# A change to a kernel

A Trainium2 kernel in raw Bass. Each change is traced through the code before it is run; then its result is given, and at the end why.

## The inputs

From the reference program:

~~~python
kernel_name = 'mk_dlrm_tower_d1_rec_r8_325c94'
~~~

The reference program's inputs, by name, type and shape:

~~~text
dense_ctx: float32 [2048, 16]
ids: int32 [2048, 40]
tbl_0: float32 [12500, 64]
tbl_1: float32 [1250, 64]
tbl_2: float32 [1250, 64]
tbl_3: float32 [125000, 64]
tbl_4: float32 [1250, 64]
tbl_5: float32 [12500, 64]
tbl_6: float32 [125000, 64]
tbl_7: float32 [1000, 64]
tbl_8: float32 [1000, 64]
tbl_9: float32 [125000, 64]
tbl_10: float32 [12500, 64]
tbl_11: float32 [1250, 64]
tbl_12: float32 [12500, 64]
tbl_13: float32 [1250, 64]
tbl_14: float32 [1000, 64]
tbl_15: float32 [1250, 64]
tbl_16: float32 [1250, 64]
tbl_17: float32 [1250, 64]
tbl_18: float32 [1250, 64]
tbl_19: float32 [1250, 64]
tbl_20: float32 [1000, 64]
tbl_21: float32 [1000, 64]
tbl_22: float32 [1250, 64]
tbl_23: float32 [1000, 64]
tbl_24: float32 [1250, 64]
tbl_25: float32 [12500, 64]
tbl_26: float32 [12500, 64]
tbl_27: float32 [1250, 64]
tbl_28: float32 [1250, 64]
tbl_29: float32 [12500, 64]
tbl_30: float32 [1250, 64]
tbl_31: float32 [1000, 64]
tbl_32: float32 [1000, 64]
tbl_33: float32 [1000, 64]
tbl_34: float32 [1000, 64]
tbl_35: float32 [1250, 64]
tbl_36: float32 [1250, 64]
tbl_37: float32 [1000, 64]
tbl_38: float32 [1000, 64]
tbl_39: float32 [1250, 64]
W_top1: float32 [796, 512]
b_top1: float32 [512]
W_top2: float32 [512, 256]
b_top2: float32 [256]
W_top3: float32 [256, 1]
L0_rec_W: float32 [780, 64, 64]
~~~

## The kernel

This version passes the check below.

~~~python
import concourse.bass as bass
import concourse.mybir as mybir
import numpy as np
from contextlib import ExitStack
B, F, D, DENSE = 2048, 40, 64, 16
N1, N2 = 512, 256
P128 = 128
SIZES = (512, 512, 512, 512)
GROUPS = len(SIZES)
GB = max(SIZES)
FIRST_ROW = [sum(SIZES[:_g]) for _g in range(GROUPS)]
TILES = [_s // P128 for _s in SIZES]
PAIRS = F // 2
JP = 4
J0 = PAIRS - JP
B_ROWS = 8
B_PAIRS = 2 * B_ROWS * 2 * JP
def row_items(k):
    last = J0 if k < B_ROWS else PAIRS
    out = [("b", k)] if k < B_ROWS else []
    out += [("a", k, jp) for jp in range(last - 1, k, -1)]
    return out + ([("d", k)] if k % 2 == 0 else [])
def group_units(g):
    out, owed = [], []
    for k in reversed(range(PAIRS)):
        items = row_items(k)
        if items and items[0][0] == "b":
            owed += [("b", k, t) for t in range(TILES[g])]
            items = items[1:]
        for n, item in enumerate(items):
            out.append(item)
            if owed and (n % 2 or k == 0):
                out.append(owed.pop(0))
    return out[:-6] + owed + out[-6:]
GROUP_UNITS = [group_units(_g) for _g in range(GROUPS)]
U0 = [sum(len(_u) for _u in GROUP_UNITS[:_g]) for _g in range(GROUPS + 1)]
UNITS = [(_g, _u) for _g in range(GROUPS) for _u in GROUP_UNITS[_g]]
TOTAL = len(UNITS)
A_AT = [_n for _n in range(TOTAL) if UNITS[_n][1][0] != "b"]
B_AT = [_n for _n in range(TOTAL) if UNITS[_n][1][0] == "b"]
A_INDEX = {_n: _a for _a, _n in enumerate(A_AT)}
B_INDEX = {_n: _b for _b, _n in enumerate(B_AT)}
A_ITEMS = [_u for _u in GROUP_UNITS[0] if _u[0] != "b"]
QUADS = len(A_ITEMS) // 2
PART = 32
PART_ENDS = (QUADS - 2 * PART, QUADS - PART, QUADS)
ZT = 2 * len(PART_ENDS) + 1
H2 = ZT - 3
DENSE_AT = ((24, 0), (56, 8))
B0 = [sum(B_ROWS * _t for _t in TILES[:_g]) for _g in range(GROUPS + 1)]
def z_part(q):
    part = sum(q >= end for end in PART_ENDS)
    return part, q - (PART_ENDS[part - 1] if part else 0)
def z_place(block, half):
    part, at = z_part(block // 4)
    return 32 * (block % 4) + at, 2 * part + half
def unit_pairs(item):
    k = item[1]
    if item[0] == "d":
        return [(0, 1, 2 * k, 2 * k + 1, False), (1, 0, 2 * k + 2, 2 * k + 3, True)]
    return [(b, h, 2 * k + b, 2 * item[2] + h, False) for b in range(2) for h in range(2)]
U_SLOTS, P_SLOTS, PB_SLOTS, STAGE_SLOTS = 3, 8, 2, 5
LAG = 3
MLP_STEPS = N1 // P128 + N2 // P128 + 1
W_COLS, WB_COLS = 2 * D, 2 * JP * D
CHUNK, W_SLOTS = 10 * W_COLS, 3
def w_layout():
    at, place = 0, {}
    for unit in GROUP_UNITS[0]:
        item = unit[:2] if unit[0] == "b" else unit
        if item in place:
            continue
        cols = WB_COLS if item[0] == "b" else W_COLS
        if at % CHUNK + cols > CHUNK:
            at += CHUNK - at % CHUNK
        place[item] = at
        at += cols
    return place, -(-at // CHUNK)
W_AT, W_LOADS = w_layout()
def w_of(n):
    g, unit = UNITS[n]
    at = W_AT[unit[:2] if unit[0] == "b" else unit]
    return g * W_LOADS + at // CHUNK, at % CHUNK
W_LAST = {}
for _n in range(TOTAL):
    W_LAST[w_of(_n)[0]] = _n
FIRST_USE = {}
for _n in range(TOTAL):
    _g, _u = UNITS[_n]
    FIRST_USE.setdefault((_g, _u[1]), _n)
    if _u[0] != "b":
        FIRST_USE.setdefault((_g, _u[2] if _u[0] == "a" else _u[1] + 1), _n)
def gathers(m):
    return 2 * TILES[m // PAIRS]
def stage_index(m):
    g, r = divmod(m, PAIRS)
    return g * (PAIRS - JP) + r - JP
def ring_count(m):
    g, r = divmod(m, PAIRS)
    if r < JP:
        return sum(gathers(x * PAIRS + r) for x in range(g + 1))
    return sum(gathers(x) for x in range(m + 1)
               if x % PAIRS >= JP and (stage_index(m) - stage_index(x)) % STAGE_SLOTS == 0)
RAMP_UNITS, PAIR_LEAD = 112, 8
def pace(m):
    return RAMP_UNITS + (m - PAIRS) * (TOTAL // GROUPS) // PAIRS
def gather_after(m, i):
    if m < PAIRS:
        return 0
    return pace(m) + (pace(m + 1) - pace(m)) * i // gathers(m)
def tr_at(m):
    g, r = divmod(m, PAIRS)
    first = FIRST_USE[g, PAIRS - 1 - r]
    if g == 0:
        return first - 0.5 + 0.01 * r if r < 9 else min(first - 4.5, 6.4 * m - 16)
    return min(pace(m) + PAIR_LEAD + 10.3, first - 1.5 + 0.01 * r)
def red_at(q):
    return min(A_AT[2 * q + 1] + LAG + 0.1, TOTAL - 0.4 + 0.0001 * q)
def ztr_at(g):
    return B_AT[B0[g + 1] - 1] + 5.2
def mlp_at(g, m):
    at = red_at((g + 1) * QUADS - 1)
    return at + 0.01 * (m + 1) if g == GROUPS - 1 else int(at) + (m + 1 + (m >= 4) + (m == 6)) * 4 + 0.6
def pe_order():
    steps = [(tr_at(m), ("tr", *divmod(m, PAIRS))) for m in range(GROUPS * PAIRS)]
    steps += [(n, ("main", UNITS[n][0], n)) for n in range(TOTAL)]
    steps += [(red_at(q), ("red", *divmod(q, QUADS))) for q in range(GROUPS * QUADS)]
    steps += [(ztr_at(g), ("ztr", g, 0)) for g in range(GROUPS)]
    steps += [(mlp_at(g, m), ("mlp", g, m)) for g in range(GROUPS) for m in range(MLP_STEPS)]
    return [s for _, s in sorted(steps, key=lambda x: x[0])]
PE_STEPS = pe_order()
U_USES = [s for s in PE_STEPS if s[0] != "red"]
U_AT = {s: k for k, s in enumerate(U_USES)}
def act_order():
    steps = [(tr_at(m) + 0.00001, ("v", *divmod(m, PAIRS))) for m in range(GROUPS * PAIRS)]
    steps += [(red_at(g * QUADS + end - 1) + 0.00001, ("z", g, p)) for g in range(GROUPS)
              for p, end in enumerate(PART_ENDS)]
    steps += [(ztr_at(g) + 0.00001, ("zb", g, 0)) for g in range(GROUPS)]
    steps += [(mlp_at(g, m) + 0.00001, ("mlp", g, m)) for g in range(GROUPS) for m in range(MLP_STEPS)]
    return [s for _, s in sorted(steps, key=lambda x: x[0])]
ACT_STEPS = act_order()
Z_STEPS = [s for s in ACT_STEPS if s[0] in ("z", "zb")]
Z_COUNT = {s: n + 1 for n, s in enumerate(Z_STEPS)}
def z_tiles(step):
    return (ZT - 1,) if step[0] == "zb" else (2 * step[2], 2 * step[2] + 1)
def build(nc, ids, tables, dense_t, w_units, w1, b1, w2, b2, w3, y):
    fp32, i32 = mybir.dt.float32, mybir.dt.int32
    ALU = mybir.AluOpType
    ACT = mybir.ActivationFunctionType
    AX = mybir.AxisListType
    ctx = ExitStack()
    with ctx:
        def sb(name, shape, dt=fp32):
            return ctx.enter_context(nc.sbuf_tensor(name, shape, dt))
        def sem(name):
            return ctx.enter_context(nc.semaphore(name))
        V = sb("V", [P128, 2, PAIRS, GB])
        VN = sb("VN", [P128, 2, GB // P128, WB_COLS])
        wf = sb("wf", [P128, W_SLOTS, CHUNK])
        P = sb("P", [P128, P_SLOTS, 2, GB])
        PB = sb("PB", [P128, PB_SLOTS, 2, WB_COLS])
        zB = sb("zB", [P128, GB // P128, B_PAIRS])
        z = sb("z", [P128, ZT, GB])
        w1s = sb("w1s", [P128, ZT, N1])
        w2s = sb("w2s", [P128, N1 // P128, N2])
        w3s = sb("w3s", [P128, N2 // P128])
        b1s = sb("b1s", [P128, N1 // P128])
        b2s = sb("b2s", [P128, N2 // P128])
        h1 = sb("h1", [P128, N1 // P128, GB])
        stage = sb("stage", [P128, STAGE_SLOTS, GB // P128, P128])
        idx = sb("idx", [P128, B // P128, F], i32)
        ident = sb("ident", [P128, P128])
        sel = sb("sel", [P128, 63])
        Ups = ctx.enter_context(nc.psum_tensor("Ups", [P128, U_SLOTS, 2, 512], fp32))
        Zps = ctx.enter_context(nc.psum_tensor("Zps", [P128, 2, 512], fp32))
        idx_loaded = sem("idx_loaded")
        consts_loaded = sem("consts_loaded")
        ident_zeroed = sem("ident_zeroed")
        ident_ready = sem("ident_ready")
        sel_zeroed = sem("sel_zeroed")
        sel_ready = sem("sel_ready")
        gathered = [sem(f"gathered{n}") for n in range(STAGE_SLOTS)]
        natural = [sem(f"natural{n}") for n in range(JP)]
        wf_loaded = [sem(f"wf_loaded{n}") for n in range(W_SLOTS)]
        dense_loaded = sem("dense_loaded")
        tr_done = sem("tr_done")
        main_done = sem("main_done")
        red_done = sem("red_done")
        ztr_done = sem("ztr_done")
        mlp_done = sem("mlp_done")
        mul_done = sem("mul_done")
        b_done = sem("b_done")
        v_done = sem("v_done")
        z_done = sem("z_done")
        mlp_out = sem("mlp_out")
        y_written = sem("y_written")
        block = ctx.enter_context(nc.Block())
        def wait(eng, s, value):
            if value > 0:
                eng.wait_ge(s, value)
        def natural_rows(m, t):
            g, r = divmod(m, PAIRS)
            if r < JP:
                at = P128 * (JP - 1 - r)
                return VN[:, g % 2, t, at:at + P128]
            return stage[:, stage_index(m) % STAGE_SLOTS, t, :]
        def landed(m):
            r = m % PAIRS
            return natural[r] if r < JP else gathered[stage_index(m) % STAGE_SLOTS]
        @block.sync
        def _(sp):
            sp.dma_start(idx[:, :, :], ids).then_inc(idx_loaded, 16)
            for c in range(GROUPS * W_LOADS):
                if c == W_SLOTS:
                    for dst, src in (
                        (w1s[:, :, :], w1),
                        (w2s[:, :, :], w2.rearrange("(k p) n -> p k n", p=P128)),
                        (w3s[:, :], w3),
                        (b1s[:, :], b1),
                        (b2s[:, :], b2),
                    ):
                        sp.dma_start(dst, src).then_inc(consts_loaded, 16)
                if c >= W_SLOTS:
                    sp.wait_ge(main_done, W_LAST[c - W_SLOTS] + 1)
                x = c % W_LOADS
                sp.dma_start(wf[:, c % W_SLOTS, :], w_units[:, x * CHUNK:(x + 1) * CHUNK]
                             ).then_inc(wf_loaded[c % W_SLOTS], 16)
            sp.wait_ge(y_written, 16 * GROUPS)
        @block.gpsimd
        def _(pool):
            pool.memset(ident[:, :], 0.0).then_inc(ident_zeroed, 1)
            pool.wait_ge(ident_zeroed, 1)
            pool.affine_select(out=ident[:, :], in_=ident[:, :], compare_op=ALU.not_equal, fill=1.0, base=0,
                               pattern=[[-1, P128]], channel_multiplier=1).then_inc(ident_ready, 1)
            pool.wait_ge(idx_loaded, 16)
            for m in range(GROUPS * PAIRS):
                g, r = divmod(m, PAIRS)
                if r == 0 and g > 1:
                    pool.wait_ge(mul_done, U0[g - 1])
                if r >= JP and stage_index(m) >= STAGE_SLOTS:
                    before = stage_index(m) - STAGE_SLOTS
                    pool.wait_ge(tr_done, before // (PAIRS - JP) * PAIRS + before % (PAIRS - JP) + JP + 1)
                for t in range(TILES[g]):
                    for f in range(2):
                        wait(pool, mul_done, gather_after(m, 2 * t + f))
                        field = 2 * (PAIRS - 1 - r) + f
                        pool.indirect_dma_start(
                            out=natural_rows(m, t)[:, D * f:D * f + D], out_offset=None, in_=tables[field][:, :],
                            in_offset=bass.IndirectOffsetOnAxis(
                                ap=idx[:, FIRST_ROW[g] // P128 + t, field:field + 1], axis=0),
                        ).then_inc(landed(m), 16)
        @block.scalar
        def _(act):
            for step in ACT_STEPS:
                kind, g, x = step
                rows = SIZES[g]
                if kind == "v":
                    slot = U_AT[("tr", g, x)] % U_SLOTS
                    act.wait_ge(tr_done, g * PAIRS + x + 1)
                    if g > 1:
                        act.wait_ge(mul_done, U0[g - 1])
                    act.copy(V[:, g % 2, PAIRS - 1 - x, :rows], Ups[:, slot, 0, :rows]).then_inc(v_done, 1)
                elif kind == "z":
                    act.wait_ge(red_done, g * QUADS + PART_ENDS[x])
                    if g:
                        act.wait_ge(mlp_done, (g - 1) * MLP_STEPS + 4)
                    if g and 2 * x == H2:
                        act.wait_ge(y_written, 16 * g)
                    act.copy(z[:, 2 * x:2 * x + 2, :rows], Zps[:, :, :rows]).then_inc(z_done, 1)
                    if x == 0:
                        act.wait_ge(z_done, Z_COUNT[step])
                        for at, n in DENSE_AT:
                            act.dma_start(z[at:at + 8, 0, :rows], dense_t[n:n + 8, FIRST_ROW[g]:FIRST_ROW[g] + rows]
                                          ).then_inc(dense_loaded, 16)
                elif kind == "zb":
                    slot = U_AT[("ztr", g, 0)] % U_SLOTS
                    act.wait_ge(ztr_done, g + 1)
                    if g:
                        act.wait_ge(mlp_done, (g - 1) * MLP_STEPS + 4)
                    act.copy(z[:, ZT - 1, :rows], Ups[:, slot, 0, :rows]).then_inc(z_done, 1)
                else:
                    slot = U_AT[("mlp", g, x)] % U_SLOTS
                    out = Ups[:, slot, 0, :rows]
                    if g == 0 and x == 0:
                        act.wait_ge(consts_loaded, 16 * 5)
                    act.wait_ge(mlp_done, g * MLP_STEPS + x + 1)
                    if x < 4:
                        act.activation(h1[:, x, :rows], out, ACT.Relu, bias=b1s[:, x:x + 1]).then_inc(mlp_out, 1)
                    elif x < 6:
                        act.activation(z[:, H2 + x - 4, :rows], out, ACT.Relu, bias=b2s[:, x - 4:x - 3]
                                       ).then_inc(mlp_out, 1)
                    else:
                        act.copy(z[0:1, H2, :rows], out[0:1, :]).then_inc(mlp_out, 1)
                        act.wait_ge(mlp_out, (g + 1) * MLP_STEPS)
                        act.dma_start(y[FIRST_ROW[g]:FIRST_ROW[g] + rows, :].rearrange("n o -> o n"), z[0:1, H2, :rows]
                                      ).then_inc(y_written, 16)
        @block.vector
        def _(dve):
            dve.memset(sel[:, :], 0.0).then_inc(sel_zeroed, 1)
            dve.wait_ge(sel_zeroed, 1)
            dve.memset(sel[:, 31:32], 1.0).then_inc(sel_ready, 1)
            def row_sums(n):
                g, (_, k, t) = UNITS[n]
                i = B_INDEX[n]
                at = 4 * JP * (B_ROWS - 1 - k)
                dve.wait_ge(mul_done, n + 1)
                wait(dve, ztr_done, g)
                dve.tensor_reduce(zB[:, t, at:at + 4 * JP],
                                  PB[:, i % PB_SLOTS, :, :].rearrange("p b (j e) -> p (b j) e", e=D), AX.X, ALU.add
                                  ).then_inc(b_done, 1)
            owed = None
            for n in range(TOTAL):
                g, unit = UNITS[n]
                rows, slot, k = SIZES[g], U_AT[("main", g, n)] % U_SLOTS, unit[1]
                dve.wait_ge(main_done, n + 1)
                if unit[0] == "b":
                    wait(dve, b_done, B_INDEX[n] - PB_SLOTS + 1)
                    v = VN[:, g % 2, unit[2]:unit[2] + 1, :].to_broadcast([P128, 2, WB_COLS])
                    dve.tensor_tensor(PB[:, B_INDEX[n] % PB_SLOTS, :, :], Ups[:, slot, :, :], v, ALU.mult
                                      ).then_inc(mul_done, 1)
                else:
                    if unit[0] == "d":
                        v = V[:, g % 2, k:k + 2, :rows]
                    else:
                        v = V[:, g % 2, unit[2]:unit[2] + 1, :rows].to_broadcast([P128, 2, rows])
                    wait(dve, red_done, (A_INDEX[n] - P_SLOTS) // 2 + 1)
                    dve.tensor_tensor(P[:, A_INDEX[n] % P_SLOTS, :, :rows], Ups[:, slot, :, :rows], v, ALU.mult
                                      ).then_inc(mul_done, 1)
                if owed is not None:
                    row_sums(owed)
                owed = n if unit[0] == "b" else None
        @block.tensor
        def _(pe):
            pe.wait_ge(ident_ready, 1)
            pe.wait_ge(sel_ready, 1)
            def wait_slot(step):
                at = U_AT[step] - U_SLOTS
                if at < 0:
                    return
                kind, g, x = U_USES[at]
                if kind == "main":
                    pe.wait_ge(mul_done, x + 1)
                elif kind == "tr":
                    pe.wait_ge(v_done, g * PAIRS + x + 1)
                elif kind == "ztr":
                    pe.wait_ge(z_done, Z_COUNT[("zb", g, 0)])
                else:
                    pe.wait_ge(mlp_out, g * MLP_STEPS + x + 1)
            for step in PE_STEPS:
                kind, g, x = step
                size = SIZES[g]
                if kind != "red":
                    wait_slot(step)
                    slot = U_AT[step] % U_SLOTS
                if kind == "tr":
                    m = g * PAIRS + x
                    pe.wait_ge(landed(m), 16 * ring_count(m))
                    for t in range(TILES[g]):
                        last = pe.transpose(Ups[:, slot, 0, P128 * t:P128 * (t + 1)], natural_rows(m, t), ident[:, :])
                    last.then_inc(tr_done, 1)
                elif kind == "main":
                    unit = UNITS[x][1]
                    k = unit[1]
                    c, at = w_of(x)
                    pe.wait_ge(wf_loaded[c % W_SLOTS], 16 * (c // W_SLOTS + 1))
                    pe.wait_ge(v_done, g * PAIRS + PAIRS - k)
                    for strip in range(4):
                        out = slice(32 * strip, 32 * strip + 32)
                        for b in range(2):
                            rows = slice(D * b, D * b + D)
                            if unit[0] == "b":
                                r0 = P128 * unit[2] + 32 * strip
                                last = pe.matmul(Ups[out, slot, b, :], V[rows, g % 2, k, r0:r0 + 32],
                                                 wf[rows, c % W_SLOTS, at:at + WB_COLS], start=True, stop=True)
                            else:
                                field = k + 1 if unit[0] == "d" and b else k
                                last = pe.matmul(Ups[out, slot, b, :size],
                                                 wf[rows, c % W_SLOTS, at + 32 * strip:at + 32 * strip + 32],
                                                 V[rows, g % 2, field, :size], start=True, stop=True)
                    last.then_inc(main_done, 1)
                elif kind == "red":
                    part, at = z_part(x)
                    second = A_AT[2 * (g * QUADS + x) + 1]
                    pe.wait_ge(mul_done, second + 1)
                    if at == 0:
                        copied = ("z", g, part - 1) if part else ("z", g - 1, len(PART_ENDS) - 1)
                        wait(pe, z_done, Z_COUNT.get(copied, 0))
                    for strip in range(4):
                        a = 2 * (g * QUADS + x) + strip // 2
                        out = slice(32 * strip, 32 * strip + 32)
                        for h in range(2):
                            rows = slice(D * h, D * h + D)
                            last = pe.matmul(Zps[out, h, :size], sel[rows, 31 - at:63 - at],
                                             P[rows, a % P_SLOTS, strip % 2, :size],
                                             start=at == 0, stop=x + 1 == PART_ENDS[part])
                    last.then_inc(red_done, 1)
                elif kind == "ztr":
                    pe.wait_ge(b_done, B0[g + 1])
                    for t in range(TILES[g]):
                        last = pe.transpose(Ups[:, slot, 0, P128 * t:P128 * (t + 1)], zB[:, t, :], ident[:, :])
                    last.then_inc(ztr_done, 1)
                elif x < 4:
                    if x == 0:
                        pe.wait_ge(consts_loaded, 16 * 5)
                        pe.wait_ge(dense_loaded, 16 * len(DENSE_AT) * (g + 1))
                    ready = [s for s in Z_STEPS if s[1] == g]
                    tiles = [(s, k) for s in ready for k in z_tiles(s)]
                    for n, (s, k) in enumerate(tiles):
                        if x == 0:
                            pe.wait_ge(z_done, Z_COUNT[s])
                        last = pe.matmul(Ups[:, slot, 0, :size], w1s[:, k, P128 * x:P128 * (x + 1)], z[:, k, :size],
                                         start=n == 0, stop=n == ZT - 1)
                    last.then_inc(mlp_done, 1)
                elif x < 6:
                    for k in range(4):
                        if x == 4:
                            pe.wait_ge(mlp_out, g * MLP_STEPS + k + 1)
                        last = pe.matmul(Ups[:, slot, 0, :size], w2s[:, k, P128 * (x - 4):P128 * (x - 3)],
                                         h1[:, k, :size], start=k == 0, stop=k == 3)
                    last.then_inc(mlp_done, 1)
                else:
                    for k in range(2):
                        pe.wait_ge(mlp_out, g * MLP_STEPS + 5 + k)
                        last = pe.matmul(Ups[0:1, slot, 0, :size], w3s[:, k:k + 1], z[:, H2 + k, :size],
                                         start=k == 0, stop=k == 1)
                    last.then_inc(mlp_done, 1)
def kernel(**inputs):
    import concourse.bacc as bacc
    from concourse.bass_utils import run_bass_kernel_spmd
    W = np.asarray(inputs["L0_rec_W"])
    W1 = np.asarray(inputs["W_top1"])
    first = {}
    for i in range(F):
        first[i] = sum(F - 1 - a for a in range(i)) - i - 1
    wu = np.zeros((2, D, W_LOADS * CHUNK), W.dtype)
    w1 = np.zeros((P128, ZT, N1), W1.dtype)
    for n, item in enumerate(A_ITEMS):
        for block, half, i, j, turned in unit_pairs(item):
            at = W_AT[item] + D * half
            wu[block, :, at:at + D] = W[first[i] + j].T if turned else W[first[i] + j]
            row, tile = z_place(2 * n + block, half)
            w1[row, tile] = W1[first[i] + j]
    for k in range(B_ROWS):
        for b in range(2):
            for j in range(2 * JP):
                pair = first[2 * k + b] + 2 * J0 + j
                at = W_AT["b", k] + D * j
                wu[b, :, at:at + D] = W[pair]
                w1[4 * JP * (B_ROWS - 1 - k) + 2 * JP * b + j, ZT - 1] = W1[pair]
    pairs = F * (F - 1) // 2
    for at, n in DENSE_AT:
        w1[at:at + 8, 0] = W1[pairs + n:pairs + n + 8]
    arrays = {
        "ids": np.ascontiguousarray(np.asarray(inputs["ids"]).reshape(B // P128, P128, F).transpose(1, 0, 2)),
        "dense_t": np.ascontiguousarray(np.asarray(inputs["dense_ctx"]).T),
        "w_units": wu.reshape(P128, W_LOADS * CHUNK),
        "w1": w1,
        "b1": np.ascontiguousarray(np.asarray(inputs["b_top1"]).reshape(-1, P128).T),
        "w2": np.ascontiguousarray(inputs["W_top2"]),
        "b2": np.ascontiguousarray(np.asarray(inputs["b_top2"]).reshape(-1, P128).T),
        "w3": np.ascontiguousarray(np.asarray(inputs["W_top3"]).reshape(-1, P128).T),
    }
    for f in range(F):
        arrays[f"tbl_{f}"] = np.ascontiguousarray(inputs[f"tbl_{f}"])
    nc = bacc.Bacc("TRN2", target_bir_lowering=False, num_devices=1)
    t = {k: nc.dram_tensor(k, a.shape, mybir.dt.from_np(a.dtype), kind="ExternalInput").ap()
         for k, a in arrays.items()}
    y = nc.dram_tensor("y", [B, 1], mybir.dt.float32, kind="ExternalOutput").ap()
    build(nc, t["ids"], [t[f"tbl_{f}"] for f in range(F)], t["dense_t"], t["w_units"], t["w1"], t["b1"],
          t["w2"], t["b2"], t["w3"], y)
    r = run_bass_kernel_spmd(nc, [arrays], core_ids=[0])
    return r.results[0]["y"]
~~~

## The check

Each version is built for the chip and then run in the instruction-level simulator with its race detector on. The run must end, and the outputs must be finite and agree with the reference within bounds. A version can fail by a data race, a semaphore race, a deadlock, NaN or inf, wrong values, a read of memory that it has not written, or a refusal by the build. The simulator fills memory that was never written with NaN and refuses most reads of bytes that still belong to an earlier tile. The race detector takes semaphore waits and drains, with what follows from them, as order. Queue order serves between TensorE's matmuls and transposes, except in the row-tile case below; on another engine it does not order a compute instruction's write after an earlier compute instruction's read, whatever the distance. It also counts as data races, when nothing orders them, two engines on one PSUM bank and 32-partition quadrant, reads included; two matmuls from different row tiles of one tiling mode into one bank and quadrant; and two Pool instructions in which different Q7 cores both read or both write the same 16 partitions, the cores being counted from each operand's start partition. A wait on an engine's compute instruction covers its earlier compute instructions. Most reads of SBUF or PSUM bytes last written under another tensor's name are refused, padding included.

## Change 1, to the kernel above

~~~diff
--- before.py
+++ after.py
@@ -13,7 +13,7 @@
 PAIRS = F // 2
 JP = 4
 J0 = PAIRS - JP
-B_ROWS = 8
+B_ROWS = 16
 B_PAIRS = 2 * B_ROWS * 2 * JP
 def row_items(k):
     last = J0 if k < B_ROWS else PAIRS
@@ -21,17 +21,19 @@
     out += [("a", k, jp) for jp in range(last - 1, k, -1)]
     return out + ([("d", k)] if k % 2 == 0 else [])
 def group_units(g):
-    out, owed = [], []
+    out, owed, due = [], [], 0
     for k in reversed(range(PAIRS)):
         items = row_items(k)
         if items and items[0][0] == "b":
             owed += [("b", k, t) for t in range(TILES[g])]
             items = items[1:]
-        for n, item in enumerate(items):
+        for item in items:
             out.append(item)
-            if owed and (n % 2 or k == 0):
+            due = min(due + (1 if g == 0 else 0.52), 1)
+            if owed and due == 1:
                 out.append(owed.pop(0))
-    return out[:-6] + owed + out[-6:]
+                due = 0
+    return out[:-8] + owed + out[-8:]
 GROUP_UNITS = [group_units(_g) for _g in range(GROUPS)]
 U0 = [sum(len(_u) for _u in GROUP_UNITS[:_g]) for _g in range(GROUPS + 1)]
 UNITS = [(_g, _u) for _g in range(GROUPS) for _u in GROUP_UNITS[_g]]
@@ -45,28 +47,37 @@
 PART = 32
 PART_ENDS = (QUADS - 2 * PART, QUADS - PART, QUADS)
 ZT = 2 * len(PART_ENDS) + 1
-H2 = ZT - 3
-DENSE_AT = ((24, 0), (56, 8))
+ZB_TILE = ZT - 2
+H2 = ZB_TILE - 2
+DENSE_ROW = 16
 B0 = [sum(B_ROWS * _t for _t in TILES[:_g]) for _g in range(GROUPS + 1)]
 def z_part(q):
     part = sum(q >= end for end in PART_ENDS)
     return part, q - (PART_ENDS[part - 1] if part else 0)
 def z_place(block, half):
     part, at = z_part(block // 4)
-    return 32 * (block % 4) + at, 2 * part + half
+    if part == 0:
+        return 32 * (block % 4) + at + PART_ENDS[0] * half, 0
+    return 32 * (block % 4) + at, 2 * part - 1 + half
 def unit_pairs(item):
     k = item[1]
     if item[0] == "d":
         return [(0, 1, 2 * k, 2 * k + 1, False), (1, 0, 2 * k + 2, 2 * k + 3, True)]
     return [(b, h, 2 * k + b, 2 * item[2] + h, False) for b in range(2) for h in range(2)]
-U_SLOTS, P_SLOTS, PB_SLOTS, STAGE_SLOTS = 3, 8, 2, 5
+def on_act(i):
+    return i % 3 != 2
+def act_sums(i):
+    return sum(on_act(x) for x in range(i))
+def v_slot(g, k):
+    return 2 * J0 + k - J0 if k >= J0 else g % 2 * J0 + k
+U_SLOTS, P_SLOTS, PB_SLOTS, STAGE_SLOTS = 3, 8, 3, 4
 LAG = 3
 MLP_STEPS = N1 // P128 + N2 // P128 + 1
 W_COLS, WB_COLS = 2 * D, 2 * JP * D
 CHUNK, W_SLOTS = 10 * W_COLS, 3
-def w_layout():
+def w_layout(g):
     at, place = 0, {}
-    for unit in GROUP_UNITS[0]:
+    for unit in GROUP_UNITS[g]:
         item = unit[:2] if unit[0] == "b" else unit
         if item in place:
             continue
@@ -76,14 +87,18 @@
         place[item] = at
         at += cols
     return place, -(-at // CHUNK)
-W_AT, W_LOADS = w_layout()
+W_PLACES = [w_layout(_g) for _g in range(min(GROUPS, 2))]
+W_LOADS = [W_PLACES[min(_g, 1)][1] for _g in range(GROUPS)]
+CHUNKS = [(_g, _x) for _g in range(GROUPS) for _x in range(W_LOADS[_g])]
+W_SETS = [0, W_LOADS[0], W_LOADS[0] + W_LOADS[1]]
 def w_of(n):
     g, unit = UNITS[n]
-    at = W_AT[unit[:2] if unit[0] == "b" else unit]
-    return g * W_LOADS + at // CHUNK, at % CHUNK
+    at = W_PLACES[min(g, 1)][0][unit[:2] if unit[0] == "b" else unit]
+    return sum(W_LOADS[:g]) + at // CHUNK, at % CHUNK
 W_LAST = {}
 for _n in range(TOTAL):
     W_LAST[w_of(_n)[0]] = _n
+J_LAST = [max(_n for _n in range(TOTAL) if UNITS[_n][0] == _g and UNITS[_n][1][1] >= J0) for _g in range(GROUPS)]
 FIRST_USE = {}
 for _n in range(TOTAL):
     _g, _u = UNITS[_n]
@@ -117,7 +132,7 @@
 def red_at(q):
     return min(A_AT[2 * q + 1] + LAG + 0.1, TOTAL - 0.4 + 0.0001 * q)
 def ztr_at(g):
-    return B_AT[B0[g + 1] - 1] + 5.2
+    return B_AT[B0[g + 1] - 1] + 7.2
 def mlp_at(g, m):
     at = red_at((g + 1) * QUADS - 1)
     return at + 0.01 * (m + 1) if g == GROUPS - 1 else int(at) + (m + 1 + (m >= 4) + (m == 6)) * 4 + 0.6
@@ -132,17 +147,22 @@
 U_USES = [s for s in PE_STEPS if s[0] != "red"]
 U_AT = {s: k for k, s in enumerate(U_USES)}
 def act_order():
-    steps = [(tr_at(m) + 0.00001, ("v", *divmod(m, PAIRS))) for m in range(GROUPS * PAIRS)]
+    steps = [(tr_at(m) + 0.3, ("v", *divmod(m, PAIRS))) for m in range(GROUPS * PAIRS)]
     steps += [(red_at(g * QUADS + end - 1) + 0.00001, ("z", g, p)) for g in range(GROUPS)
-              for p, end in enumerate(PART_ENDS)]
+              for p, end in enumerate(PART_ENDS) if p]
+    steps += [(red_at(g * QUADS + PART_ENDS[0] - 1) + 0.00001, ("z0", g, 0)) for g in range(GROUPS)]
+    steps += [(B_AT[i] + 1.5 + 0.2 * j, ("sum", i, j)) for i in range(len(B_AT)) if on_act(i) for j in range(4 * JP)]
     steps += [(ztr_at(g) + 0.00001, ("zb", g, 0)) for g in range(GROUPS)]
     steps += [(mlp_at(g, m) + 0.00001, ("mlp", g, m)) for g in range(GROUPS) for m in range(MLP_STEPS)]
     return [s for _, s in sorted(steps, key=lambda x: x[0])]
 ACT_STEPS = act_order()
 Z_STEPS = [s for s in ACT_STEPS if s[0] in ("z", "zb")]
 Z_COUNT = {s: n + 1 for n, s in enumerate(Z_STEPS)}
+Z0_BEFORE = {A_AT[2 * (_g * QUADS + PART_ENDS[0]) - 1] + LAG + 2: _g for _g in range(GROUPS)}
+def z0_tile(g):
+    return ZT if g % 2 else 0
 def z_tiles(step):
-    return (ZT - 1,) if step[0] == "zb" else (2 * step[2], 2 * step[2] + 1)
+    return (ZB_TILE, ZB_TILE + 1) if step[0] == "zb" else (2 * step[2] - 1, 2 * step[2])
 def build(nc, ids, tables, dense_t, w_units, w1, b1, w2, b2, w3, y):
     fp32, i32 = mybir.dt.float32, mybir.dt.int32
     ALU = mybir.AluOpType
@@ -154,13 +174,13 @@
             return ctx.enter_context(nc.sbuf_tensor(name, shape, dt))
         def sem(name):
             return ctx.enter_context(nc.semaphore(name))
-        V = sb("V", [P128, 2, PAIRS, GB])
+        V = sb("V", [P128, 2 * J0 + JP, GB])
         VN = sb("VN", [P128, 2, GB // P128, WB_COLS])
         wf = sb("wf", [P128, W_SLOTS, CHUNK])
         P = sb("P", [P128, P_SLOTS, 2, GB])
         PB = sb("PB", [P128, PB_SLOTS, 2, WB_COLS])
         zB = sb("zB", [P128, GB // P128, B_PAIRS])
-        z = sb("z", [P128, ZT, GB])
+        z = sb("z", [P128, ZT + 1, GB])
         w1s = sb("w1s", [P128, ZT, N1])
         w2s = sb("w2s", [P128, N1 // P128, N2])
         w3s = sb("w3s", [P128, N2 // P128])
@@ -189,7 +209,10 @@
         ztr_done = sem("ztr_done")
         mlp_done = sem("mlp_done")
         mul_done = sem("mul_done")
-        b_done = sem("b_done")
+        sums_act = sem("sums_act")
+        sums_dve = sem("sums_dve")
+        z0_copied = sem("z0_copied")
+        z0_done = sem("z0_done")
         v_done = sem("v_done")
         z_done = sem("z_done")
         mlp_out = sem("mlp_out")
@@ -210,7 +233,7 @@
         @block.sync
         def _(sp):
             sp.dma_start(idx[:, :, :], ids).then_inc(idx_loaded, 16)
-            for c in range(GROUPS * W_LOADS):
+            for c, (group, load) in enumerate(CHUNKS):
                 if c == W_SLOTS:
                     for dst, src in (
                         (w1s[:, :, :], w1),
@@ -222,7 +245,12 @@
                         sp.dma_start(dst, src).then_inc(consts_loaded, 16)
                 if c >= W_SLOTS:
                     sp.wait_ge(main_done, W_LAST[c - W_SLOTS] + 1)
-                x = c % W_LOADS
+                for g in range(GROUPS):
+                    if c == w_of(J_LAST[g])[0] + 4:
+                        sp.wait_ge(z0_done, g + 1)
+                        sp.dma_start(z[DENSE_ROW:DENSE_ROW + DENSE, z0_tile(g), :SIZES[g]],
+                                     dense_t[:, FIRST_ROW[g]:FIRST_ROW[g] + SIZES[g]]).then_inc(dense_loaded, 16)
+                x = W_SETS[min(group, 1)] + load
                 sp.dma_start(wf[:, c % W_SLOTS, :], w_units[:, x * CHUNK:(x + 1) * CHUNK]
                              ).then_inc(wf_loaded[c % W_SLOTS], 16)
             sp.wait_ge(y_written, 16 * GROUPS)
@@ -253,31 +281,45 @@
         def _(act):
             for step in ACT_STEPS:
                 kind, g, x = step
+                if kind == "sum":
+                    n = B_AT[g]
+                    (group, (_, k, t)), (b, j) = UNITS[n], divmod(x, 2 * JP)
+                    at = 4 * JP * (B_ROWS - 1 - k) + x
+                    if x == 0:
+                        act.wait_ge(mul_done, n + 1)
+                        wait(act, ztr_done, group)
+                    p = PB[:, g % PB_SLOTS, b, D * j:D * j + D]
+                    last = act.activation(p, p, ACT.Copy, accum_out=zB[:, t, at:at + 1])
+                    if x == 4 * JP - 1:
+                        last.then_inc(sums_act, 1)
+                    continue
                 rows = SIZES[g]
                 if kind == "v":
                     slot = U_AT[("tr", g, x)] % U_SLOTS
                     act.wait_ge(tr_done, g * PAIRS + x + 1)
+                    if x < JP and g:
+                        act.wait_ge(mul_done, J_LAST[g - 1] + 1)
+                    if x >= JP and g > 1:
+                        act.wait_ge(mul_done, U0[g - 1])
+                    act.copy(V[:, v_slot(g, PAIRS - 1 - x), :rows], Ups[:, slot, 0, :rows]).then_inc(v_done, 1)
+                elif kind == "z0":
+                    act.wait_ge(red_done, g * QUADS + PART_ENDS[0])
                     if g > 1:
-                        act.wait_ge(mul_done, U0[g - 1])
-                    act.copy(V[:, g % 2, PAIRS - 1 - x, :rows], Ups[:, slot, 0, :rows]).then_inc(v_done, 1)
+                        act.wait_ge(mlp_done, (g - 2) * MLP_STEPS + 4)
+                    act.copy(z[:, z0_tile(g), :rows], Zps[:, 0, :rows]).then_inc(z0_copied, 1)
                 elif kind == "z":
                     act.wait_ge(red_done, g * QUADS + PART_ENDS[x])
                     if g:
                         act.wait_ge(mlp_done, (g - 1) * MLP_STEPS + 4)
-                    if g and 2 * x == H2:
+                    if g and 2 * x - 1 == H2:
                         act.wait_ge(y_written, 16 * g)
-                    act.copy(z[:, 2 * x:2 * x + 2, :rows], Zps[:, :, :rows]).then_inc(z_done, 1)
-                    if x == 0:
-                        act.wait_ge(z_done, Z_COUNT[step])
-                        for at, n in DENSE_AT:
-                            act.dma_start(z[at:at + 8, 0, :rows], dense_t[n:n + 8, FIRST_ROW[g]:FIRST_ROW[g] + rows]
-                                          ).then_inc(dense_loaded, 16)
+                    act.copy(z[:, 2 * x - 1:2 * x + 1, :rows], Zps[:, :, :rows]).then_inc(z_done, 1)
                 elif kind == "zb":
                     slot = U_AT[("ztr", g, 0)] % U_SLOTS
                     act.wait_ge(ztr_done, g + 1)
                     if g:
                         act.wait_ge(mlp_done, (g - 1) * MLP_STEPS + 4)
-                    act.copy(z[:, ZT - 1, :rows], Ups[:, slot, 0, :rows]).then_inc(z_done, 1)
+                    act.copy(z[:, ZB_TILE:ZB_TILE + 2, :rows], Ups[:, slot, :, :rows]).then_inc(z_done, 1)
                 else:
                     slot = U_AT[("mlp", g, x)] % U_SLOTS
                     out = Ups[:, slot, 0, :rows]
@@ -307,28 +349,38 @@
                 wait(dve, ztr_done, g)
                 dve.tensor_reduce(zB[:, t, at:at + 4 * JP],
                                   PB[:, i % PB_SLOTS, :, :].rearrange("p b (j e) -> p (b j) e", e=D), AX.X, ALU.add
-                                  ).then_inc(b_done, 1)
+                                  ).then_inc(sums_dve, 1)
             owed = None
             for n in range(TOTAL):
                 g, unit = UNITS[n]
                 rows, slot, k = SIZES[g], U_AT[("main", g, n)] % U_SLOTS, unit[1]
                 dve.wait_ge(main_done, n + 1)
                 if unit[0] == "b":
-                    wait(dve, b_done, B_INDEX[n] - PB_SLOTS + 1)
+                    i = B_INDEX[n] - PB_SLOTS
+                    if i >= 0 and on_act(i):
+                        dve.wait_ge(sums_act, act_sums(i + 1))
+                    elif i >= 0:
+                        dve.wait_ge(sums_dve, i + 1 - act_sums(i + 1))
                     v = VN[:, g % 2, unit[2]:unit[2] + 1, :].to_broadcast([P128, 2, WB_COLS])
                     dve.tensor_tensor(PB[:, B_INDEX[n] % PB_SLOTS, :, :], Ups[:, slot, :, :], v, ALU.mult
                                       ).then_inc(mul_done, 1)
                 else:
                     if unit[0] == "d":
-                        v = V[:, g % 2, k:k + 2, :rows]
+                        v = V[:, v_slot(g, k):v_slot(g, k) + 2, :rows]
                     else:
-                        v = V[:, g % 2, unit[2]:unit[2] + 1, :rows].to_broadcast([P128, 2, rows])
+                        jp = v_slot(g, unit[2])
+                        v = V[:, jp:jp + 1, :rows].to_broadcast([P128, 2, rows])
                     wait(dve, red_done, (A_INDEX[n] - P_SLOTS) // 2 + 1)
                     dve.tensor_tensor(P[:, A_INDEX[n] % P_SLOTS, :, :rows], Ups[:, slot, :, :rows], v, ALU.mult
                                       ).then_inc(mul_done, 1)
                 if owed is not None:
                     row_sums(owed)
-                owed = n if unit[0] == "b" else None
+                owed = n if unit[0] == "b" and not on_act(B_INDEX[n]) else None
+                if n in Z0_BEFORE:
+                    g = Z0_BEFORE[n]
+                    z0 = z[:, z0_tile(g), :SIZES[g]]
+                    dve.wait_ge(z0_copied, g + 1)
+                    dve.tensor_tensor(z0, Zps[:, 1, :SIZES[g]], z0, ALU.add).then_inc(z0_done, 1)
         @block.tensor
         def _(pe):
             pe.wait_ge(ident_ready, 1)
@@ -370,45 +422,52 @@
                             rows = slice(D * b, D * b + D)
                             if unit[0] == "b":
                                 r0 = P128 * unit[2] + 32 * strip
-                                last = pe.matmul(Ups[out, slot, b, :], V[rows, g % 2, k, r0:r0 + 32],
+                                last = pe.matmul(Ups[out, slot, b, :], V[rows, v_slot(g, k), r0:r0 + 32],
                                                  wf[rows, c % W_SLOTS, at:at + WB_COLS], start=True, stop=True)
                             else:
                                 field = k + 1 if unit[0] == "d" and b else k
                                 last = pe.matmul(Ups[out, slot, b, :size],
                                                  wf[rows, c % W_SLOTS, at + 32 * strip:at + 32 * strip + 32],
-                                                 V[rows, g % 2, field, :size], start=True, stop=True)
+                                                 V[rows, v_slot(g, field), :size], start=True, stop=True)
                     last.then_inc(main_done, 1)
                 elif kind == "red":
                     part, at = z_part(x)
                     second = A_AT[2 * (g * QUADS + x) + 1]
                     pe.wait_ge(mul_done, second + 1)
                     if at == 0:
-                        copied = ("z", g, part - 1) if part else ("z", g - 1, len(PART_ENDS) - 1)
-                        wait(pe, z_done, Z_COUNT.get(copied, 0))
+                        if part == 1:
+                            pe.wait_ge(z0_done, g + 1)
+                        else:
+                            copied = ("z", g, part - 1) if part else ("z", g - 1, len(PART_ENDS) - 1)
+                            wait(pe, z_done, Z_COUNT.get(copied, 0))
                     for strip in range(4):
                         a = 2 * (g * QUADS + x) + strip // 2
                         out = slice(32 * strip, 32 * strip + 32)
                         for h in range(2):
                             rows = slice(D * h, D * h + D)
-                            last = pe.matmul(Zps[out, h, :size], sel[rows, 31 - at:63 - at],
+                            to = at if part else at + PART_ENDS[0] * h
+                            last = pe.matmul(Zps[out, h, :size], sel[rows, 31 - to:63 - to],
                                              P[rows, a % P_SLOTS, strip % 2, :size],
                                              start=at == 0, stop=x + 1 == PART_ENDS[part])
                     last.then_inc(red_done, 1)
                 elif kind == "ztr":
-                    pe.wait_ge(b_done, B0[g + 1])
-                    for t in range(TILES[g]):
-                        last = pe.transpose(Ups[:, slot, 0, P128 * t:P128 * (t + 1)], zB[:, t, :], ident[:, :])
+                    pe.wait_ge(sums_act, act_sums(B0[g + 1]))
+                    pe.wait_ge(sums_dve, B0[g + 1] - act_sums(B0[g + 1]))
+                    for h in range(2):
+                        for t in range(TILES[g]):
+                            last = pe.transpose(Ups[:, slot, h, P128 * t:P128 * (t + 1)],
+                                                zB[:, t, P128 * h:P128 * (h + 1)], ident[:, :])
                     last.then_inc(ztr_done, 1)
                 elif x < 4:
                     if x == 0:
                         pe.wait_ge(consts_loaded, 16 * 5)
-                        pe.wait_ge(dense_loaded, 16 * len(DENSE_AT) * (g + 1))
+                        pe.wait_ge(dense_loaded, 16 * (g + 1))
                     ready = [s for s in Z_STEPS if s[1] == g]
-                    tiles = [(s, k) for s in ready for k in z_tiles(s)]
+                    tiles = [(None, z0_tile(g))] + [(s, k) for s in ready for k in z_tiles(s)]
                     for n, (s, k) in enumerate(tiles):
-                        if x == 0:
+                        if x == 0 and s:
                             pe.wait_ge(z_done, Z_COUNT[s])
-                        last = pe.matmul(Ups[:, slot, 0, :size], w1s[:, k, P128 * x:P128 * (x + 1)], z[:, k, :size],
+                        last = pe.matmul(Ups[:, slot, 0, :size], w1s[:, k % ZT, P128 * x:P128 * (x + 1)], z[:, k, :size],
                                          start=n == 0, stop=n == ZT - 1)
                     last.then_inc(mlp_done, 1)
                 elif x < 6:
@@ -432,28 +491,34 @@
     first = {}
     for i in range(F):
         first[i] = sum(F - 1 - a for a in range(i)) - i - 1
-    wu = np.zeros((2, D, W_LOADS * CHUNK), W.dtype)
+    wu = np.zeros((2, D, W_SETS[-1] * CHUNK), W.dtype)
     w1 = np.zeros((P128, ZT, N1), W1.dtype)
+    for g, (places, _) in enumerate(W_PLACES):
+        for item, at in places.items():
+            at += W_SETS[g] * CHUNK
+            if item[0] == "b":
+                for b in range(2):
+                    for j in range(2 * JP):
+                        wu[b, :, at + D * j:at + D * j + D] = W[first[2 * item[1] + b] + 2 * J0 + j]
+            else:
+                for block, half, i, j, turned in unit_pairs(item):
+                    w = W[first[i] + j]
+                    wu[block, :, at + D * half:at + D * half + D] = w.T if turned else w
     for n, item in enumerate(A_ITEMS):
-        for block, half, i, j, turned in unit_pairs(item):
-            at = W_AT[item] + D * half
-            wu[block, :, at:at + D] = W[first[i] + j].T if turned else W[first[i] + j]
+        for block, half, i, j, _ in unit_pairs(item):
             row, tile = z_place(2 * n + block, half)
             w1[row, tile] = W1[first[i] + j]
     for k in range(B_ROWS):
         for b in range(2):
             for j in range(2 * JP):
-                pair = first[2 * k + b] + 2 * J0 + j
-                at = W_AT["b", k] + D * j
-                wu[b, :, at:at + D] = W[pair]
-                w1[4 * JP * (B_ROWS - 1 - k) + 2 * JP * b + j, ZT - 1] = W1[pair]
+                at = 4 * JP * (B_ROWS - 1 - k) + 2 * JP * b + j
+                w1[at % P128, ZB_TILE + at // P128] = W1[first[2 * k + b] + 2 * J0 + j]
     pairs = F * (F - 1) // 2
-    for at, n in DENSE_AT:
-        w1[at:at + 8, 0] = W1[pairs + n:pairs + n + 8]
+    w1[DENSE_ROW:DENSE_ROW + DENSE, 0] = W1[pairs:]
     arrays = {
         "ids": np.ascontiguousarray(np.asarray(inputs["ids"]).reshape(B // P128, P128, F).transpose(1, 0, 2)),
         "dense_t": np.ascontiguousarray(np.asarray(inputs["dense_ctx"]).T),
-        "w_units": wu.reshape(P128, W_LOADS * CHUNK),
+        "w_units": wu.reshape(P128, W_SETS[-1] * CHUNK),
         "w1": w1,
         "b1": np.ascontiguousarray(np.asarray(inputs["b_top1"]).reshape(-1, P128).T),
         "w2": np.ascontiguousarray(inputs["W_top2"]),
~~~

### Trace

**Step 1. The diff, hunk by hunk.**
- `B_ROWS` 8 to 16: the b units and `B_PAIRS` (256).
- `group_units`: a `due` counter paces the b units; the tail is `out[:-8] + owed + out[-8:]`.
- `ZB_TILE`, `H2`, `DENSE_ROW`, `z_place`: z tiles are renumbered and part 0 is folded into one tile.
- `on_act`, `act_sums`, `v_slot`; slots are `PB_SLOTS` 3 and `STAGE_SLOTS` 4.
- `w_layout(g)`, `CHUNKS`, `W_SETS`, `J_LAST`: two weight layouts.
- `ztr_at`: offset 5.2 becomes 7.2.
- `act_order`: v at +0.3, new `z0` and `sum` steps; `Z0_BEFORE`, `z0_tile`.
- Buffers V (36 fields), z (8 tiles); semaphores `sums_act`, `sums_dve`, `z0_copied`, `z0_done` replace `b_done`.
- Sync: the dense DMA moves here.
- Scalar: sums into zB, J-field waits, z0 copy, two-tile zb copy.
- Vector: PB waits, V slots, the z0 add.
- Tensor: V slots, folded red, two-bank ztr, MLP tile list.
- Host: `wu` and `w1` packing.

**Step 2. Counts.** For k < 16, `row_items` gives 15-k a items, 120 in all; k = 16..19 gives 6; there are 10 d items. That is 136 A items, so `QUADS` = 68 and `PART_ENDS` = (4, 36, 68). B units are 16*4 = 64, so a group has 200 units and `TOTAL` = 800. Pairs: 126*4 + 10*2 + 16*16 = 780 = 40*39/2, so all are covered.

**Step 3. Space.** Bytes per partition: V 73728, VN 16384, wf 15360, P 32768, PB 12288, zB 4096, z 16384, w1s 14336, w2s 4096, w3s/b1s/b2s 32, h1 8192, stage 8192, idx 2560, ident 512, sel 252. The sum is 209180, about 209250 with small padding. The limit of about 208 KiB is 212992, and the earlier version summed to 211228. It fits. PSUM stays at 6 + 2 banks.

**Step 4. V fields 16..19 are now shared between groups. Can they be overwritten early?** Readers in a group are the units with k >= 16 only, because for k < 16 the a items stop at jp = 15 and d(14) reads 14 and 15. The copy for x < JP runs after `act.wait_ge(mul_done, J_LAST[g - 1] + 1)`, which covers DVE, and PE through main_done. For k < 16 the halves alternate and `U0[g - 1]` guards them. The d slices never straddle 15/16, since k is even.

**Step 5. PB and zB.** With 3 slots, slots 0 and 1 are summed on Scalar and slot 2 on Vector. Unit i = 3 waits `sums_act >= act_sums(1)` = 1; i = 5 waits `sums_dve >= 3 - act_sums(3)` = 1. Both counts match. The 16 activations of one i end with the increment at x = 15, and B_AT increases with i, so the increments come in order even where two units interleave. The in-place activation reads and writes its own 64 columns. A zB rewrite in group g waits ztr_done >= g, and ztr waits both sum semaphores. No unordered pair appears here.

**Step 6. Part 0 of Zps.** `to` is 0..3 for h = 0 and 4..7 for h = 1, and other rows of each strip get zeros. Scalar copies bank 0 after red_done; Vector then adds bank 1 after `z0_copied`; PE's part 1 waits `z0_done`. The add has one PSUM input, which the Trainium skill's PSUM page allows (at most one tensor input from PSUM). Dense rows 16..31 are written after `z0_done`; w1 row `DENSE_ROW` matches. The tile is reused two groups later after `mlp_done >= (g-2)*7+4`.

**Step 7. Can the sync wait on `z0_done` block weights?** J_LAST[0] is about unit 7. The wait comes at its chunk + 4, whereas z0 is added after about unit 12, using that chunk or the next. This does not block.

**Step 8. Where does the last b unit of a group fall?** Take g >= 1, rate 0.52. Rows 18..16 supply 8 items with `owed` empty, so `due = min(due + 0.52, 1)` reaches 1 and stays. Row 15 adds 4 b units and no other item. Row 14's first item pops one and sets due = 0; the second gives 0.52; the third gives min(1.04, 1) = 1 and pops. Pops therefore follow odd items 1, 3, 5 and so on, as long as `owed` is not empty.

Is it ever empty? After row 2: 98 items, 49 pops, 56 added. After row 1: 112 items, 56 pops, 60 added. Row 0 adds 4 and has 16 items (15 a + 1 d), numbers 113..128; the 8 left are popped after 113, 115, ..., 127. Earlier rows keep a surplus too (row 14: 1 of 8; row 7: 40 items less the last 4 still leaves pops far below the 36 added). So `owed` ends empty, and `out` ends with item 127, b, item 128. The tail expression inserts nothing, and the last b is at group index 198 rather than before the last eight.

**Step 9. ztr against the MLP on PE.** `ztr_at(g)` is `B_AT[B0[g + 1] - 1] + 7.2`.
- Group 1: 398 + 7.2 = 405.2. `mlp_at(1, 0)`: red_at = 399 + 3.1 = 402.1, giving 402 + 4 + 0.6 = 406.6. ztr is first.
- Group 2: 605.2 against 606.6, likewise.
- Group 3: 798 + 7.2 = 805.2. `red_at(271)` = min(802.1, 799.6 + 0.0271) = 799.6271, and for the last group `mlp_at` = at + 0.01*(m + 1), from 799.6371 to 799.6971.

`pe_order` sorts by these keys, so on PE all seven MLP steps of group 3 stand before ("ztr", 3, 0), which is the very last step.

**Step 10. Does mlp (3, 0) need ztr (3)?** Its code takes `ready = [s for s in Z_STEPS if s[1] == g]`, which holds ("zb", 3, 0), and executes `pe.wait_ge(z_done, Z_COUNT[s])`. zb is the last Z step, so its count is 4*3 = 12. The twelfth increment comes from Scalar's zb copy, after `act.wait_ge(ztr_done, g + 1)` = 4. That increment belongs to PE's step behind the wait. z_done stops at 11 at most, and PE waits for ever. Scalar's order is no rescue: its zb(3) key is 805.20001, also behind its mlp(3) steps, which wait for mlp_done from PE.

In the version before, the last b was at most `TOTAL - 7`, and +5.2 gave 798.2, below 799.6. The pair 8 and 7.2 assumes the same, but no b unit is left over for that place.

**Step 11. Remaining places.** The zb copy reads both banks that ztr wrote. `w1s[:, k % ZT, ...]` maps tile 7 to 0. H2 = 3, and part 2 writes tiles 3 and 4 under the y_written wait. The v key at +0.3 stays ahead of sum keys at n + 1.5 that depend on it.

**Step 12. Weighing.** No race or illegal operand was found. The cycle in steps 9 and 10 depends only on static order, so it holds on every schedule: PE should stall at the first MLP step of the last group. The forecast is a deadlock.

Verdict before the run: it deadlocks (chance of passing: 4 in 100).

### Result

The version deadlocked.

~~~text
DeadlockException: Deadlock detected!
simulate(): machine quiescent with 47 timeline(s) still parked — deadlock:
  core 0 I-20655: parked on SemWait { wait: SyncWait { sync_type: semaphore, id: 129, ant_name: Some("z_done"), wait_mode: sem_ge_imm, wait_value: Some(12), wait_reg: None }, receive_overhead_ns: 29 }
  core 0 I-20712: parked on SemWait { wait: SyncWait { sync_type: semaphore, id: 131, ant_name: Some("y_written"), wait_mode: sem_ge_imm, wait_value: Some(64), wait_reg: None }, receive_overhead_ns: 0 }
  core 0 I-20722: parked on SemWait { wait: SyncWait { sync_type: semaphore, id: 97, ant_name: Some("barrier_Pool_Activation_PE_DVE_SP_release"), wait_mode: sem_ge_imm, wait_value: Some(1), wait_reg: None }, receive_overhead_ns: 11 }
[cut]
~~~

## Trying a fix

Steps 8 to 10 found this: I-20655 is PE's `z_done` wait for 12, and the `y_written` wait for 64 follows from it. Row 0 must pop its eight owed b units early; moving `ztr_at` alone would leave Scalar's last sums, keyed 799.5 to 802.5, behind its MLP steps.

~~~diff
--- before.py
+++ after.py
@@ -30,5 +30,5 @@
         for item in items:
             out.append(item)
-            due = min(due + (1 if g == 0 else 0.52), 1)
+            due = min(due + (1 if g == 0 or k == 0 else 0.52), 1)
             if owed and due == 1:
                 out.append(owed.pop(0))
~~~

Row 0 starts with eight b units owed and has 16 items, so eight pops follow its first eight items. The last b is at 791: Scalar's sums end at key 795.5, ztr and zb stand at 798.2, before the MLP at 799.6371. Group 0 is unchanged. Weight chunks, slot waits and z counts are recomputed from the new order, and PB reuse resembles group 0's. A race hidden by the deadlock is the remaining risk. Chance of passing: 88 in 100.

The patched version passed the check.

The pass confirms that moving the last b unit away from group 3's end removes the deadlock; the patched version was not run on a chip. It cures the fault and gives up the 0.52 pace in row 0 of groups 1 to 3. Two claims need correcting. "Row 0 must pop": other placements that keep the last b away from the end should also do, such as holding back the last four b units and putting them before the last eight items. "799.5 to 802.5, behind": the sum at 799.5 precedes 799.6371, and the other fifteen follow. `out[:-8] + owed` still moves nothing.

## Why change 1 failed

The deciding rule is that an engine cannot pass its own wait, and both engines issue in the order of the sorted keys. It comes from the code and the message. Before the change every earlier row emptied `owed`, so row 0 had only its own four b units, popped them after its first four items, and left the last b at group index 187. With `B_ROWS` at 16 and a pop after every second item in groups 1 to 3, row 0 has eight b units owed, and its 16 items are only just enough to place them. A chip should hang too: the Trainium skill's page on debugging hangs lists an unsatisfiable set of semaphore waits as a cause (not run).

The trace in hindsight. The forecast of a deadlock was right. Step 8 decided it, by finding that `owed` ends empty and that the last b sits at group index 198, and steps 9 and 10 turned that into sort keys and a wait. A recount gives the same 128 items, 64 pops, 209180 bytes and 211228 bytes before. The failing run stopped on the deadlock, so it settles nothing about races among the instructions that it did not reach. The patched version keeps the code of steps 4 to 7 and 11, so its pass closes those doubts for the simulator only.

To carry over. When a change repaces units whose positions feed sort keys such as `ztr_at`, recompute the last unit of each kind in the last group and compare the keys of producer and waiter, above all where another key is capped near `TOTAL`. Check also that a tail slice still holds only the units it assumes.
